# A change to a kernel

A Trainium2 kernel in raw Bass. Each change is traced through the code before it is run; then its result is given, and at the end why.

## The inputs

From the reference program:

~~~python
kernel_name = 'mk_adaln_ffn_d1_seqx_r2_647b9e'
~~~

The reference program's inputs, by name, type and shape:

~~~text
x: float32 [32, 128, 2048]
itok_B_78_3631: int32 [32]
L0_cond_log_dt: float32 [128]
L0_cond_C: float32 [128, 64, 2]
L0_cond_log_A_real: float32 [128, 64]
L0_cond_A_imag: float32 [128, 64]
L0_cond_D: float32 [128]
L0_ffn_w_gate: float32 [1024, 2048]
L0_ffn_s_wgate: float32 [1024]
L0_ffn_w_up: float32 [1024, 2048]
L0_ffn_s_wup: float32 [1024]
L0_ffn_w_down: float32 [2048, 1024]
L0_ffn_s_wdown: float32 [2048]
L0_ffn_inv_gate: float32 [2048]
L0_ffn_inv_up: float32 [2048]
L0_ffn_inv_inter: float32 [1024]
~~~

## The kernel

This version passes the check below. Parts that the changes do not touch are left out, as marked.

~~~python
import math
import concourse.bass as bass
from concourse import mybir
from contextlib import ExitStack
F32 = mybir.dt.float32
BF16 = mybir.dt.bfloat16
F16 = mybir.dt.float16
I32 = mybir.dt.int32
U8 = mybir.dt.uint8
ALU = mybir.AluOpType
ACT = mybir.ActivationFunctionType
AX = mybir.AxisListType
B, H, L = 32, 128, 2048
INNER = 1024
P = 128
NB = L // P
CPG = P // B
GROUPS = H // CPG
COLS = NB * B
MODES = 64
SUPER = 2 * P
STATES = L // SUPER - 1
SCOLS = STATES * B
STEPS = 3
SPLITS = ((0, 6), (1, 5), (2, 4), (4, 7))
KIN = INNER // P
QMAX = 127.0
ROUND = 1.5 * 2.0 ** 23
KSCALE = 128.0
LIMIT = 10.0
PAD = P
KROW = PAD + SUPER
NPOW = 11
LOG_C, NC_E = 5, 32
NC_F = SUPER // NC_E
ROUND_H = 512 // NC_E
K_ROUNDS = H // ROUND_H
GROW_H = 88
FIRST_H = 2 * CPG
W_P1, W_P2, W_LAM, W_E1, W_E2, W_ALL = 0, 5, 10, 16, 24, 32
TWO_PI = 2.0 * math.pi
C1 = 6.28125
C2 = 0.0019350051879882812
C3 = TWO_PI - C1 - C2
LN2_HI = 0.693359375
LN2_LO = math.log(2.0) - LN2_HI
def program(nc, x_tok, x_conv, lens, log_dt, c_ri, log_ar, a_im, d_row, w_gate, s_gate, w_up, s_up,
            w_down, s_down, inv_gate, inv_up, inv_inter, out):
    ctx = ExitStack()
    with ctx:
        def sb(name, shape, dt):
            return ctx.enter_context(nc.sbuf_tensor(name, shape, dt))
        def ps(name, shape, dt):
            return ctx.enter_context(nc.psum_tensor(name, shape, dt))
        def sem(name):
            return ctx.enter_context(nc.semaphore(name))
        kpad = nc.dram_tensor("kpad", (H, 2, KROW), F16, kind="Internal")
        z_dram = nc.dram_tensor("z_dram", (P, H * NC_E), F32, kind="Internal")
        e_dram = nc.dram_tensor("e_dram", (P, H * 2 * NC_F), F32, kind="Internal")
        lam_dram = nc.dram_tensor("lam_dram", (P, GROUPS, 2 * 2 * STEPS * CPG), F16, kind="Internal")
        wg = sb("wg", [P, NB, INNER], BF16)
        wu = sb("wu", [P, NB, INNER], BF16)
        wd = sb("wd", [P, KIN, L], BF16)
# ... lines 64 to 75 left out
        tab_c = sb("tab_c", [P, CPG, 2, SUPER], F16)
        zs = sb("zs", [P, 2, CPG, NC_E], F32)
        es = sb("es", [P, CPG, 2, NC_F], F32)
        lam_s = sb("lam_s", [P, 2, STEPS, CPG, 2], F16)
        lam = sb("lam", [P, 2, STEPS, CPG, 2, MODES], F16)
        d32 = tab_b[:, :, :, :].rearrange("p a b c -> p (a b c)").bitcast(F32).rearrange(
            "p (h a c) -> p h a c", h=CPG, a=NC_F)
# ... lines 83 to 94 left out
        amax = sb("amax", [P, 2], F32)
# ... lines 96 to 108 left out
        room = wd[:, :, :].rearrange("p a b -> p (a b)").bitcast(F32)
        z_all = room.rearrange("p (f h c) -> p f h c", f=2, h=H)
        grow_t = xs[:, :, :].rearrange("p f (h c) -> p f h c", h=H)
        grow_s = inv_gu[:, 1, :].rearrange("p (f h c) -> p f h c", f=2, h=H)
        win = xs[:, :, :].rearrange("p f l -> p (f l)").rearrange("p (w k n) -> p w k n", k=2, n=MODES)
        win_f = xo[:, 0:L // 2].rearrange("p (w k n) -> p w k n", k=2, n=MODES)
        z32 = xo[:, L // 2:L].rearrange("p (a r n) -> p a r n", r=2, n=MODES)
        e_all = inv_gu[:, 0, :].rearrange("p (h e a) -> p h e a", e=2, a=NC_F)
        zb = sw_d[:, 0:2 * (NPOW + 1) * MODES].rearrange("p (k r n) -> p k r n", r=2, n=MODES)
        nz = NPOW * MODES
# ... lines 119 to 122 left out
        pw_a, pw_w, pw_m, pw_q = (room[:, k * nz:(k + 1) * nz] for k in range(4))
        zt_p = qf[:, 0:10 * H].rearrange("p (w h) -> p w h", h=H)
        zt_f = qTf[:, 0:NC_F * H].rearrange("p (w h) -> p w h", h=H)
        t_pool = [v[:, 512 * k:512 * k + 512].rearrange("p (a n) -> p a n", n=MODES)
                  for v in (inv_i, sw_g) for k in range(2)]
        uf = u[:, :, :, :].rearrange("p a b c -> p (a b c)").bitcast(F32)
        cin = uf[:, 0:2 * MODES].rearrange("p (n r) -> p n r", r=2)
        ar = uf[:, 128:192]
        ai = uf[:, 192:256]
        sm = [uf[:, 256 + 64 * k:320 + 64 * k] for k in range(14)]
        ea = uf[:, 1200:1265]
        len_t = uf[:, 1280:1280 + B].bitcast(I32)
        root = uf[:, 1320:1320 + 2 * MODES].rearrange("p (r n) -> p r n", r=2)
        tbf = tab_t[:, :, :, :].rearrange("p a b c -> p (a b c)")
        identf = tbf[:, 0:256].bitcast(F32)
        drow = tbf[0:1, 256:512].bitcast(F32)
        lam16 = tbf[:, 512:2048].rearrange("p (g k) -> p g k", g=GROUPS)
        zero = tab_c[:, 0, :, 0:PAD]
        k_st = xs[:, :, :].rearrange("p f l -> p (f l)").bitcast(F16).rearrange("p (g h c) -> p g h c", g=2, h=H)
        iota_t = xc[:, :].bitcast(I32)
        y_ps = ps("y_ps", [P, 2, COLS], F32)
        s_ps = ps("s_ps", [P, CPG, 256], F32)
        tp_ps = ps("tp_ps", [P, 2, 1024], BF16)
        mm_ps = ps("mm_ps", [P, 2, 512], F32)
        mm_bf = mm_ps[:, :, :].rearrange("p a b -> p (a b)").bitcast(BF16).rearrange("p (a b) -> p a b", a=2)
        s_flat = s_ps[:, :, :].rearrange("p a b -> p (a b)")
        s_bf = s_flat.bitcast(BF16).rearrange("p (a b) -> p a b", a=2)
        s_16 = s_flat.bitcast(F16)
        k_ps = [y_ps[:, 0, :], y_ps[:, 1, :], mm_ps[:, 0, :], mm_ps[:, 1, :]]
        turn_ps = [mm_ps[:, 0, :], mm_ps[:, 1, :], y_ps[:, 0, :], y_ps[:, 1, :], s_flat[:, 0:512],
                   s_flat[:, 512:1024], mm_ps[:, 0, :], mm_ps[:, 1, :], y_ps[:, 0, :], y_ps[:, 1, :]]
        par_in = sem("par_in")
# ... lines 155 to 163 left out
        prep = sem("prep")
# ... lines 165 to 179 left out
        turned = sem("turned")
        moved_p = sem("moved_p")
        moved_e = sem("moved_e")
        moved_f = sem("moved_f")
        lam16_ready = sem("lam16_ready")
        lam_out = sem("lam_out")
        z_ready = sem("z_ready")
# ... lines 187 to 197 left out
        zs_in = sem("zs_in")
        d_step = sem("d_step")
        d_ready = sem("d_ready")
        c_hi = sem("c_hi")
        c_lo = sem("c_lo")
# ... lines 203 to 244 left out
        def is_int(i):
            return isinstance(i, int)
        def parts(i):
            if not is_int(i):
                return True, True, True, True
            return i < GROUPS, i + 1 < GROUPS, 1 <= i <= GROUPS, i >= 2
        def iterations(engine, one):
            for i in range(3):
                one(i)
            with engine.Fori(3, GROUPS - 1) as i:
                one(i)
            for i in range(GROUPS - 1, GROUPS + 2):
                one(i)
        def grow(engine, then, ready, hs):
            m = hs.stop - hs.start
            for k in range(LOG_C):
                n = 2 ** k
                lo, hi = slice(0, n), slice(n, 2 * n)
                room = grow_s if k < LOG_C - 1 else grow_t
                p1 = zt_p[:, k, hs].unsqueeze(2).to_broadcast([P, m, n])
                p2 = zt_p[:, LOG_C + k, hs].unsqueeze(2).to_broadcast([P, m, n])
                if k == LOG_C - 1:
                    engine.wait_ge(turned, 10)
                for f in range(2):
                    engine.tensor_tensor(out=z_all[:, f, hs, hi], in0=z_all[:, f, hs, lo], in1=p1, op=ALU.mult)
                    last = engine.tensor_tensor(out=room[:, f, hs, lo], in0=z_all[:, 1 - f, hs, lo], in1=p2,
                                                op=ALU.mult)
                then(last)
                engine.tensor_tensor(out=z_all[:, 0, hs, hi], in0=z_all[:, 0, hs, hi], in1=room[:, 0, hs, lo],
                                     op=ALU.add)
                last = engine.tensor_tensor(out=z_all[:, 1, hs, hi], in0=z_all[:, 1, hs, hi], in1=room[:, 1, hs, lo],
                                            op=ALU.subtract)
                if k < LOG_C - 1:
                    then(last)
            last.then_inc(ready, 1)
        @block.sync
        def _(sp):
            sp.dma_start(ea[:, 0:1], log_dt.rearrange("(h o) -> h o", o=1)).then_inc(par_in, 16)
            sp.dma_start(ea[:, 1:1 + MODES], log_ar).then_inc(par_in, 16)
            sp.dma_start(ai, a_im).then_inc(par_in, 16)
            sp.dma_start(cin, c_ri).then_inc(par_in, 16)
            sp.dma_start(drow, d_row.rearrange("(o h) -> o h", o=1)).then_inc(drow_in, 16)
            sp.dma_start(len_t, lens.partition_broadcast(P)).then_inc(len_in, 16)
            sp.wait_ge(zero_set, 1)
            sp.dma_start(kp[:, :, 0:PAD], zero).then_inc(zero_out, 16)
            sp.wait_ge(lam16_ready, 2)
            sp.dma_start(ld, lam16).then_inc(lam_out, 16)
            sp.wait_ge(we_ready, 1)
            sp.wait_ge(wf_ready, 1)
            for row, src in ((inv_i, inv_inter), (sw_g, s_gate), (sw_u, s_up), (sw_d, s_down)):
                sp.dma_start(row[:, :], src.partition_broadcast(P)).then_inc(tab_in, 16)
            sp.wait_ge(moved_e, 4)
            sp.dma_start(ed, e_all.rearrange("p h e a -> p (h e a)")).then_inc(e_out, 16)
            sp.wait_ge(z_ready, 2)
            za = z_all[:, 0, :, :].rearrange("p h c -> p (h c)")
            sp.dma_start(zd[:, 0:FIRST_H * NC_E], za[:, 0:FIRST_H * NC_E]).then_inc(z_out, 16)
            sp.wait_ge(mask_ready, 1)
            def load_x(g, c):
                if not (is_int(g) and g == 0 and c == 0):
                    if c == 0:
                        sp.wait_ge(u_lo, CPG * g - 1)
                    elif c == 2:
                        sp.wait_ge(u_lo, CPG * g + 1)
                    elif not (is_int(g) and g < 2):
                        sp.wait_ge(qT_done, 4 * g - 6)
                    elif g == 1:
                        sp.wait_ge(u_lo, CPG)
                sp.dma_start(x_at[c], x_conv[CPG * g + c, :, :]).then_inc(x_in[c], 16)
            def load_t(g):
                sp.dma_start(tab_t[:, :, :, :].rearrange("p a b c -> p (a b) c"),
                             bass.AP(kpad, 1 + g * (CPG * 2 * KROW), [[1, P], [KROW, 2 * CPG], [1, SUPER]])
                             ).then_inc(tt_in, 16)
            def load_z(g):
                for rows, f, p0 in ((slice(0, P), 0, 0), (slice(0, 64), 1, 64), (slice(64, P), 1, 0)):
                    sp.dma_start(zs[rows, f, :, :].rearrange("p h c -> p (h c)"),
                                 bass.AP(z_dram, g * (CPG * NC_E) + p0 * H * NC_E,
                                         [[H * NC_E, rows.stop - rows.start], [1, CPG * NC_E]])).then_inc(zs_in, 16)
                sp.dma_start(es[:, :, :, :].rearrange("p h e a -> p (h e a)"),
                             bass.AP(e_dram, g * (CPG * 2 * NC_F), [[2 * H * NC_F, P], [1, CPG * 2 * NC_F]])
                             ).then_inc(zs_in, 16)
            def load_lam(g):
                sp.dma_start(lam_s[:, :, :, :, :].rearrange("p a b c d -> p (a b c d)"), ld[:, g, :]).then_inc(ls_in, 16)
            def one(i):
                conv, state, gu, down = parts(i)
                if down:
                    if not (is_int(i) and i == 2):
                        sp.wait_ge(o_out, 16 * (i - 2))
                    sp.dma_start(xo[:, :], x_tok[i - 2, :, :]).then_inc(xo_in, 16)
                if state:
                    load_x(i + 1, 0)
                    load_x(i + 1, 1)
                    load_x(i + 1, 3)
                    load_x(i + 1, 2)
                    if down:
                        sp.wait_ge(dn_done, 4 * (i - 2) + 4)
                    else:
                        sp.wait_ge(conv_done, CPG * i + 4)
                    load_t(i + 1)
                    if not (is_int(i) and i + 2 >= GROUPS):
                        sp.wait_ge(d_step, 2 * (i + 2))
                        load_z(i + 2)
                        sp.wait_ge(lam_ready, 2 * STEPS * (i + 2))
                        load_lam(i + 2)
                if down:
                    sp.wait_ge(o_ready, 4 * (i - 2) + 4)
                    sp.dma_start(out[i - 2, :, :], xo[:, :]).then_inc(o_out, 16)
            for c in (0, 1, 3):
                load_x(0, c)
            sp.wait_ge(z_out, 16)
            sp.wait_ge(e_out, 16)
            load_z(0)
            sp.wait_ge(lam_out, 16)
            load_lam(0)
            for row, src in ((inv_gu[:, 0, :], inv_gate), (inv_gu[:, 1, :], inv_up)):
                sp.dma_start(row, src.partition_broadcast(P)).then_inc(tab_in, 16)
            for t in range(0, K_ROUNDS, 2):
                sp.wait_ge(k_hi, t + 2)
                sp.wait_ge(k_lo, t + 2)
                rows = slice(ROUND_H * t, ROUND_H * t + 2 * ROUND_H)
                for g in range(2):
                    sp.dma_start(kp[rows, g, PAD:KROW].rearrange("h (a c) -> a h c", c=NC_E),
                                 k_st[0:NC_F, g, rows, :]).then_inc(k_out[min(t, 1)], 16)
            sp.wait_ge(k_out[0], 32)
            sp.wait_ge(zero_out, 16)
            load_t(0)
            load_x(0, 2)
            sp.dma_start(zd[:, FIRST_H * NC_E:H * NC_E], za[:, FIRST_H * NC_E:H * NC_E]).then_inc(z_rest, 16)
            sp.wait_ge(d_step, 2)
            load_z(1)
            sp.wait_ge(lam_ready, 2 * STEPS)
            load_lam(1)
            sp.wait_ge(z_rest, 16)
            sp.wait_ge(k_out[1], 32 * (K_ROUNDS // 2 - 1))
# ... lines 378 to 385 left out
        def _(pool):
# ... lines 387 to 402 left out
            def turn(ins):
                step[0] += 1
                ins.then_inc(angle, 1)
                pool.wait_ge(angle, step[0])
# ... lines 407 to 418 left out
            for k in range(0, NB, 4):
                for w, src in ((wg, w_gate), (wu, w_up)):
                    pool.dma_start(w[:, k:k + 4, :], src[k:k + 4, :, :].rearrange("k p n -> p k n")).then_inc(w_in, 16)
            parts_done = [0]
            def turn_c(ins):
                parts_done[0] += 1
                ins.then_inc(cplx, 1)
                pool.wait_ge(cplx, parts_done[0])
            def product(dst_r, dst_i, a_r, a_i, b_r, b_i, m):
                t0, t1, t2, t3 = (t[:, 0:m, :] for t in t_pool)
                pool.tensor_tensor(out=t0, in0=a_r, in1=b_r, op=ALU.mult)
                pool.tensor_tensor(out=t1, in0=a_i, in1=b_i, op=ALU.mult)
                pool.tensor_tensor(out=t2, in0=a_r, in1=b_i, op=ALU.mult)
                turn_c(pool.tensor_tensor(out=t3, in0=a_i, in1=b_r, op=ALU.mult))
                pool.tensor_tensor(out=dst_r, in0=t0, in1=t1, op=ALU.subtract)
                turn_c(pool.tensor_tensor(out=dst_i, in0=t2, in1=t3, op=ALU.add))
# ... lines 435 to 452 left out
            pool.wait_ge(z_one, 1)
            grow(pool, turn_c, z_ready, slice(GROW_H, H))
            def make_d(g, first):
                pool.wait_ge(zs_in, 64 * g + 64)
                if not first:
                    pool.wait_ge(s_done, CPG * g)
                for f, dst in ((0, d32), (1, d32b)):
                    if f and not first:
                        pool.wait_ge(step_done, STEPS * g)
                    pool.tensor_tensor(out=dst, in0=zs[:, f, :, :].unsqueeze(2).to_broadcast([P, CPG, NC_F, NC_E]),
                                       in1=es[:, :, f, :].unsqueeze(3).to_broadcast([P, CPG, NC_F, NC_E]),
                                       op=ALU.mult).then_inc(d_step, 1)
                pool.wait_ge(d_step, 2 * g + 2)
                pool.tensor_tensor(out=d32, in0=d32, in1=d32b, op=ALU.add).then_inc(d_ready, 1)
            def low_part(g, c):
                pool.wait_ge(u_hi, CPG * g + c + 1)
                pool.tensor_tensor(out=u[:, c, 1, :], in0=x_at[c], in1=u[:, c, 0, :], op=ALU.subtract).then_inc(u_lo, 1)
            def rotation(g, j, v):
                if j == 0 and v == 0:
                    pool.wait_ge(ls_in, 16 * g + 16)
                    pool.wait_ge(d_ready, g + 1)
                pool.tensor_tensor(
                    out=lam[:, v, j, :, :, :].rearrange("p c f n -> p (c f) n"),
                    in0=i64[:, :].unsqueeze(1).to_broadcast([P, 2 * CPG, MODES]),
                    in1=lam_s[:, v, j, :, :].rearrange("p c f -> p (c f)").unsqueeze(2).to_broadcast(
                        [P, 2 * CPG, MODES]), op=ALU.mult).then_inc(lam_ready, 1)
            def group(g, first=False):
                if first:
                    low_part(g, 0)
                make_d(g, first)
                for c in range(CPG):
                    if c or not first:
                        low_part(g, c)
                    rotation(g, c // 2, c % 2)
                for v in range(2):
                    rotation(g, 2, v)
            group(0, True)
            pool.wait_ge(z_rest, 16)
            pool.wait_ge(k_done, K_ROUNDS)
            for k in range(0, KIN, 2):
                pool.dma_start(wd[:, k:k + 2, :], w_down[k:k + 2, :, :].rearrange("k p n -> p k n")).then_inc(wd_in, 16)
            with pool.Fori(1, GROUPS) as g:
                group(g)
        @block.scalar
        def _(act):
            act.wait_ge(id_step, 10)
            act.wait_ge(angle, 14)
            act.activation(pw_m, pw_a, ACT.Abs).then_inc(abs_ready, 1)
            act.activation(pw_w, pw_a, ACT.Sin).then_inc(sin_done, 1)
            act.wait_ge(abs_ready, 1)
            act.activation(pw_m, pw_m, ACT.Sin, scale=-1.0, bias=halfpi[:, 0:1]).then_inc(sin_done, 1)
            for n in range(2):
                act.wait_ge(m_ready, n + 1)
                act.activation(sm[11 + n], sm[10], ACT.Sqrt).then_inc(m_root, 1)
            act.wait_ge(wf_raw, 1)
            act.activation(win_f[:, :, 1, :], win_f[:, :, 1, :], ACT.Copy, scale=-1.0).then_inc(wf_ready, 1)
            act.wait_ge(we_raw, 1)
            act.activation(win[:, W_E1:W_E2, 1, :], win[:, W_E1:W_E2, 0, :], ACT.Copy).then_inc(we_ready, 1)
            act.activation(win[:, W_E2:W_ALL, 0, :], win[:, W_E2:W_ALL, 1, :], ACT.Copy, scale=-1.0).then_inc(we_ready, 1)
            for t in (8, 9):
                act.wait_ge(turned, t - 3)
                act.activation(zt_f[:, 4 * (t - 8):4 * (t - 8) + 4, :], turn_ps[t].rearrange("p (w h) -> p w h", h=H),
                               ACT.Copy).then_inc(moved_f, 1)
            for t in range(4, 8):
                act.wait_ge(turned, t + 3)
                e, a = (t - 4) // 2, 4 * (t % 2)
                act.activation(e_all[:, :, e, a:a + 4].rearrange("p h a -> p a h"),
                               turn_ps[t].rearrange("p (a h) -> p a h", h=H), ACT.Copy).then_inc(moved_e, 1)
            def high_c(g):
                act.wait_ge(d_ready, g + 1)
                if is_int(g) and g == 0:
                    act.wait_ge(zero_out, 16)
                else:
                    act.wait_ge(conv_done, CPG * g)
                act.activation(tab_c[:, :, 0, :], d32.rearrange("p h a c -> p h (a c)"), ACT.Copy).then_inc(c_hi, 1)
            def turned_b(g):
                for n in range(2):
                    act.wait_ge(bT_done, 2 * g + n + 1)
                    act.activation(tab_b[:, 2 * n:2 * n + 2, :, :].rearrange("p a b c -> p (a b c)"),
                                   s_16[:, 1024 * n:1024 * n + 1024], ACT.Copy).then_inc(tb_ready, 1)
            def high_part(g, c, first=False):
                act.wait_ge(x_in[c], 16 * (g + 1) if c % 2 else 32 * g + 16 + 8 * c)
                if not first:
                    act.wait_ge(conv_done, CPG * g - CPG + c + 1)
                act.activation(u[:, c, 0, :], x_at[c], ACT.Copy).then_inc(u_hi, 1)
            def high_states(g, n):
                a, b = SPLITS[n]
                if n == 0:
                    act.wait_ge(s_done, CPG * g + CPG)
                    if not is_int(g) or g > 0:
                        act.wait_ge(conv_done, CPG * g)
                else:
                    act.wait_ge(step_done, STEPS * g + n)
                act.activation(xst[:, 0, :, B * a:B * b], s_ps[:, :, B * a:B * b], ACT.Copy,
                               scale=sign[:, 0:1]).then_inc(x_hi, 1)
            def one(i):
# ... lines 549 to 552 left out
                if down:
                    act.wait_ge(ti_ready, i - 1)
                    act.activation(qi, xsi, ACT.Copy, bias=-ROUND).then_inc(qi_ready, 1)
                    act.wait_ge(qiT_done, i - 1)
                    act.activation(qiT[:, :, :].rearrange("p k t -> p (k t)"), mm_bf[:, 1, :],
                                   ACT.Copy).then_inc(qiT_sb, 1)
                if state:
                    high_part(i + 1, 2)
# ... lines 561 to 566 left out
                if conv:
                    if state:
                        act.wait_ge(u_lo, CPG * i + 8)
                    act.wait_ge(t_ready, 2 * i + 1)
                    act.activation(q[:, 0, :], xs[:, 0, :], ACT.Copy, bias=-ROUND).then_inc(q_ready, 1)
                if state:
                    high_states(i + 1, 2)
# ... lines 574 to 576 left out
                if conv:
                    act.wait_ge(t_ready, 2 * i + 2)
                    act.wait_ge(yT_done, 2 * i + 2)
                    act.activation(q[:, 1, :], xs[:, 1, :], ACT.Copy, bias=-ROUND).then_inc(q_ready, 1)
                if state:
                    high_states(i + 1, 3)
# ... lines 583 to 585 left out
                if conv:
                    for n in range(4):
                        act.wait_ge(qT_done, 4 * i + n + 1)
                        bank = tp_ps[:, n, :] if n < 2 else s_bf[:, n - 2, :]
                        act.activation(qT[:, n // 2, 8 * (n % 2):8 * (n % 2) + 8, :].rearrange("p k t -> p (k t)"),
                                       bank, ACT.Copy).then_inc(qT_sb, 1)
            act.wait_ge(zb_ready, 1)
            act.wait_ge(r_ready, 1)
            for t in range(K_ROUNDS):
# ... lines 595 to 597 left out
                act.activation(k_st[0:NC_F, 0, ROUND_H * t:ROUND_H * t + ROUND_H, :].rearrange("p h c -> p (h c)"),
                               k_ps[t % len(k_ps)][0:NC_F, :], ACT.Copy).then_inc(k_hi, 1)
            high_part(0, 1, True)
            high_c(0)
# ... lines 602 to 608 left out
        def _(dve):
            steps = [0]
            def then(ins):
                steps[0] += 1
                ins.then_inc(prep, 1)
                dve.wait_ge(prep, steps[0])
# ... lines 615 to 644 left out
            then(dve.tensor_tensor(out=zb[:, 0:NPOW, 1, :], in0=mk, in1=sk, op=ALU.mult))
            dve.memset(amax[:, :], 0.0).then_inc(zb_ready, 1)
            zr, zi = zb[:, 0:LOG_C, 0, :], zb[:, 0:LOG_C, 1, :]
            for r in range(2):
# ... lines 649 to 653 left out
            dve.tensor_copy(wl[:, :, 1, 0, :], zb[:, 8:8 + STEPS, 1, :])
            dve.tensor_scalar(wl[:, :, 1, 1, :], zb[:, 8:8 + STEPS, 0, :], -1.0, None, ALU.mult).then_inc(wp_ready, 1)
            zr0, zi0 = zb[:, 0, 0, :], zb[:, 0, 1, :]
            c0, c1 = cin[:, :, 0], cin[:, :, 1]
# ... lines 658 to 660 left out
            def product(dst_r, dst_i, a_r, a_i, b_r, b_i, w0, w1, w2, w3):
                dve.tensor_tensor(out=w0, in0=a_r, in1=b_r, op=ALU.mult)
                dve.tensor_tensor(out=w1, in0=a_i, in1=b_i, op=ALU.mult)
                dve.tensor_tensor(out=w2, in0=a_r, in1=b_i, op=ALU.mult)
                then(dve.tensor_tensor(out=w3, in0=a_i, in1=b_r, op=ALU.mult))
                dve.tensor_tensor(out=dst_r, in0=w0, in1=w1, op=ALU.subtract)
                then(dve.tensor_tensor(out=dst_i, in0=w2, in1=w3, op=ALU.add))
# ... lines 668 to 679 left out
            then(dve.scalar_tensor_tensor(out=gi, in0=t0, scalar=2.0 * KSCALE, in1=den, op0=ALU.mult, op1=ALU.mult))
            dve.memset(amax[:, :], 0.0).then_inc(g_ready, 1)
            gzr, gzi = sm[8], sm[9]
            product(gzr, gzi, gr, gi, zr0, zi0, *sm[0:4])
# ... lines 684 to 687 left out
            def newton(x):
                then(dve.tensor_scalar(x, x, 1e-18, None, ALU.max))
                then(dve.reciprocal(t1, x))
                then(dve.tensor_tensor(out=t1, in0=t1, in1=arg, op=ALU.mult))
                then(dve.tensor_tensor(out=x, in0=x, in1=t1, op=ALU.add))
                then(dve.tensor_scalar(x, x, 0.5, None, ALU.mult))
# ... lines 694 to 704 left out
            dve.tensor_scalar(pos, gzr, 0.0, None, ALU.is_ge)
            then(dve.scalar_tensor_tensor(out=rb, in0=gzi, scalar=0.5, in1=t1, op0=ALU.mult, op1=ALU.mult))
            then(dve.tensor_tensor(out=rd, in0=ra, in1=rb, op=ALU.subtract))
            then(dve.tensor_tensor(out=rd, in0=rd, in1=pos, op=ALU.mult))
            dve.tensor_tensor(out=root[:, 0, :], in0=rb, in1=rd, op=ALU.add)
            then(dve.tensor_tensor(out=root[:, 1, :], in0=ra, in1=rd, op=ALU.subtract))
            dve.memset(amax[:, :], 0.0).then_inc(r_ready, 1)
            dve.wait_ge(iota_set, 1)
            dve.wait_ge(len_in, 16)
            dve.tensor_tensor(out=mask[:, :].rearrange("p (i b) -> p i b", b=B),
                              in0=iota_t.rearrange("p (i b) -> p i b", b=B),
                              in1=len_t.unsqueeze(1).to_broadcast([P, NB, B]), op=ALU.is_lt).then_inc(mask_ready, 1)
            for t in range(4):
                dve.wait_ge(turned, t + 1)
                src = turn_ps[t].rearrange("p (w h) -> p w h", h=H)
                lo, hi = 4 * t, min(4 * t + 4, W_LAM)
                if hi > lo:
                    last = dve.tensor_copy(zt_p[:, lo:hi, :], src[:, 0:hi - lo, :])
                if t < 2:
                    last.then_inc(moved_p, 1)
            lv = lam16.rearrange("p g (v j c f) -> p v j f g c", v=2, j=STEPS, f=2)
            def entry(k):
                at = 4 * 2 + 2 + k
                return turn_ps[at // 4][:, P * (at % 4):P * (at % 4) + P].rearrange("p (g c) -> p g c", c=CPG)
            for k in range(2 * STEPS):
                last = dve.tensor_copy(lv[:, 0, k // 2, k % 2, :, :], entry(k))
            last.then_inc(lam16_ready, 1)
            dve.wait_ge(lam16_ready, 1)
            for k in range(2 * STEPS):
                j, f = k // 2, k % 2
                last = dve.tensor_tensor(out=lv[:, 1, j, f, :, :], in0=entry(k), in1=lv[:, 0, j, f, :, :],
                                         op=ALU.subtract)
            last.then_inc(lam16_ready, 1)
            dve.wait_ge(lam16_ready, 2)
            dve.memset(amax[:, :], 0.0).then_inc(moved_p, 2)
            dve.memset(z_all[0:64, 0, :, 0], 1.0)
            dve.memset(z_all[64:P, 0, :, 0], 0.0)
            dve.memset(z_all[0:64, 1, :, 0], 0.0)
            then(dve.memset(z_all[64:P, 1, :, 0], 1.0))
            dve.memset(amax[:, :], 0.0).then_inc(z_one, 1)
            grow(dve, then, z_ready, slice(0, GROW_H))
            def low_k(t):
                hs = slice(ROUND_H * t, ROUND_H * t + ROUND_H)
                dve.wait_ge(k_hi, t + 1)
                dve.tensor_tensor(out=k_st[0:NC_F, 1, hs, :].rearrange("p h c -> p (h c)"),
                                  in0=k_ps[t % len(k_ps)][0:NC_F, :],
                                  in1=k_st[0:NC_F, 0, hs, :].rearrange("p h c -> p (h c)"),
                                  op=ALU.subtract).then_inc(k_lo, 1)
            dve.wait_ge(drow_in, 16)
            then(dve.tensor_scalar(drow, drow, KSCALE, None, ALU.mult))
            for t in range(K_ROUNDS):
                bank, hs = k_ps[t % len(k_ps)], slice(ROUND_H * t, ROUND_H * t + ROUND_H)
                dve.wait_ge(k_done, t + 1)
                first = bank[0:1, :].rearrange("p (h c) -> p h c", c=NC_E)[:, :, 0]
                dve.tensor_tensor(out=first, in0=first, in1=drow[:, hs], op=ALU.add).then_inc(k_fixed, 1)
                if t:
                    low_k(t - 1)
            low_k(K_ROUNDS - 1)
            def low_c(g):
                dve.wait_ge(c_hi, g + 1)
                dve.tensor_tensor(out=tab_c[:, :, 1, :], in0=d32.rearrange("p h a c -> p h (a c)"),
                                  in1=tab_c[:, :, 0, :], op=ALU.subtract).then_inc(c_lo, 1)
            def low_states(g, n):
                a, b = SPLITS[n]
                dve.wait_ge(x_hi, 4 * g + n + 1)
                dve.scalar_tensor_tensor(out=xst[:, 1, :, B * a:B * b], in0=s_ps[:, :, B * a:B * b],
                                         scalar=sign[:, 0:1], in1=xst[:, 0, :, B * a:B * b], op0=ALU.mult,
                                         op1=ALU.subtract).then_inc(x_lo, 1)
            def y_rows(i, c):
                dve.wait_ge(conv_done, CPG * i + c + 1)
                if c == 0 and not (is_int(i) and i == 0):
                    dve.wait_ge(qT_done, 4 * i)
                dve.scalar_tensor_tensor(out=y[:, :, c, :], in0=y_ps[:, c % 2, :].rearrange("p (i b) -> p i b", b=B),
                                         scalar=1.0 / KSCALE, in1=mask[:, :].rearrange("p (i b) -> p i b", b=B),
                                         op0=ALU.mult, op1=ALU.mult).then_inc(y_ready, 1)
            def scaled(i, g):
                dve.wait_ge(yT_done, 2 * i + 2)
                dve.tensor_tensor(out=xs[:, g, :], in0=tp_ps[:, :, :].rearrange("p a b -> p (a b)"),
                                  in1=inv_gu[:, g, :], op=ALU.mult).then_inc(xs_ready, 1)
            def largest(i, g):
                dve.wait_ge(xs_ready, 2 * i + g + 1)
                dve.tensor_reduce(amax[:, g:g + 1], xs[:, g, :], axis=AX.X, op=ALU.max,
                                  apply_absolute_value=True).then_inc(amax_ready, 1)
            def rounded(i, g):
                n = 2 * i + g + 1
                dve.wait_ge(amax_ready, n)
                dve.tensor_scalar(sc[:, g:g + 1], amax[:, g:g + 1], 1.0 / QMAX, 1e-8, ALU.mult,
                                  ALU.max).then_inc(sc_ready, 1)
                dve.wait_ge(sc_ready, n)
                dve.reciprocal(rs[:, g:g + 1], sc[:, g:g + 1]).then_inc(rs_ready, 1)
                dve.wait_ge(rs_ready, n)
                dve.tensor_scalar(xs[:, g, :], xs[:, g, :], rs[:, g:g + 1], ROUND, ALU.mult,
                                  ALU.add).then_inc(t_ready, 1)
            def result(o, n):
                part = slice(512 * n, 512 * n + 512)
                if n == 0:
                    dve.wait_ge(xo_in, 16 * o + 16)
                dve.wait_ge(dn_done, 4 * o + n + 1)
                dve.scalar_tensor_tensor(out=mm_ps[:, n % 2, :], in0=mm_ps[:, n % 2, :], scalar=sc_i[:, 0:1],
                                         in1=sw_d[:, part], op0=ALU.mult, op1=ALU.mult).then_inc(o_scaled, 1)
                dve.wait_ge(o_scaled, 4 * o + n + 1)
                dve.tensor_tensor(out=xo[:, part], in0=mm_ps[:, n % 2, :], in1=xo[:, part],
                                  op=ALU.add).then_inc(o_ready, 1)
            def gate(m, n):
                part = slice(512 * n, 512 * n + 512)
                dve.wait_ge(gu_done, 4 * m + 2 * n + 1)
                dve.scalar_tensor_tensor(out=hgate[:, part], in0=mm_ps[:, 0, :], scalar=sc_old[:, 0:1],
                                         in1=sw_g[:, part], op0=ALU.mult, op1=ALU.mult).then_inc(g_scaled, 1)
            def up(m, n):
                part = slice(512 * n, 512 * n + 512)
                dve.wait_ge(gu_done, 4 * m + 2 * n + 2)
                dve.scalar_tensor_tensor(out=hup[:, part], in0=mm_ps[:, 1, :], scalar=sc_old[:, 1:2],
                                         in1=sw_u[:, part], op0=ALU.mult, op1=ALU.mult).then_inc(u_scaled, 1)
            def inner_a(m):
                dve.wait_ge(silu_done, 2 * m + 2)
                dve.wait_ge(u_scaled, 2 * m + 2)
                dve.tensor_tensor(out=hgate, in0=hgate, in1=hup, op=ALU.mult).then_inc(in_step, 1)
                dve.wait_ge(in_step, 6 * m + 1)
                dve.tensor_scalar(hb, hgate, LIMIT, -LIMIT, ALU.min, ALU.max).then_inc(in_step, 1)
                dve.wait_ge(in_step, 6 * m + 2)
                dve.tensor_tensor(out=xsi, in0=hb, in1=inv_i[:, :], op=ALU.mult).then_inc(in_step, 1)
            def one(i):
                conv, state, gu, down = parts(i)
                if conv:
                    y_rows(i, 0)
                if down:
                    dve.wait_ge(in_step, 6 * (i - 2) + 3)
                    dve.tensor_reduce(amax_i[:, :], xsi, axis=AX.X, op=ALU.max,
                                      apply_absolute_value=True).then_inc(in_step, 1)
                if conv:
                    y_rows(i, 1)
                if down:
# ... lines 837 to 841 left out
                    dve.wait_ge(in_step, 6 * m + 6)
                    dve.tensor_scalar(xsi, xsi, rs_i[:, 0:1], ROUND, ALU.mult, ALU.add).then_inc(ti_ready, 1)
                if conv:
                    y_rows(i, 2)
                    y_rows(i, 3)
                if gu:
                    dve.wait_ge(sc_ready, 2 * i)
                    dve.tensor_copy(sc_old[:, :], sc[:, :]).then_inc(so_ready, 1)
                if conv:
                    if down:
                        dve.wait_ge(qiT_done, i - 1)
                    scaled(i, 0)
                if state:
                    low_c(i + 1)
                if down:
                    result(i - 2, 0)
                    result(i - 2, 1)
                if conv:
                    scaled(i, 1)
                if down:
                    result(i - 2, 2)
                    result(i - 2, 3)
                if conv:
                    largest(i, 0)
                if state:
                    low_states(i + 1, 0)
                if conv:
                    rounded(i, 0)
                if state:
                    low_states(i + 1, 1)
                if conv:
                    largest(i, 1)
                if gu:
                    if conv:
                        dve.wait_ge(q_ready, 2 * i + 1)
                    dve.wait_ge(so_ready, i)
                    gate(i - 1, 0)
                if conv:
                    rounded(i, 1)
                if state:
                    low_states(i + 1, 2)
                if gu:
                    up(i - 1, 0)
                    gate(i - 1, 1)
                if state:
                    low_states(i + 1, 3)
                if gu:
                    up(i - 1, 1)
                    inner_a(i - 1)
            low_c(0)
            for n in range(4):
                low_states(0, n)
            dve.wait_ge(tab_in, 16 * 6)
            dve.wait_ge(k_out[0], 32)
            dve.wait_ge(k_out[1], 32 * (K_ROUNDS // 2 - 1))
            for i in range(2):
                one(i)
            one(2)
            with dve.Fori(3, GROUPS - 1) as i:
                one(i)
            for i in range(GROUPS - 1, GROUPS + 2):
                one(i)
        @block.tensor
        def _(pe):
            def turn(t, src):
                for k in range(4):
                    last = pe.transpose(turn_ps[t][:, P * k:P * k + P], src[:, k, :, :].rearrange("p k n -> p (k n)"),
                                        identf)
                last.then_inc(turned, 1)
            pe.wait_ge(id_step, 10)
            pe.wait_ge(wp_ready, 1)
            for t in range(4):
                turn(t, win[:, 4 * t:4 * t + 4, :, :])
            pe.wait_ge(wf_ready, 1)
            pe.wait_ge(moved_p, 4)
            for t in (8, 9):
                turn(t, win_f[:, 4 * (t - 8):4 * (t - 8) + 4, :, :])
            pe.wait_ge(we_ready, 2)
            for t in range(4, 8):
                turn(t, win[:, 4 * t:4 * t + 4, :, :])
            pe.wait_ge(moved_f, 2)
            pe.wait_ge(moved_e, 4)
            pe.wait_ge(z_ready, 2)
            for t in range(K_ROUNDS):
                if t >= len(k_ps):
                    pe.wait_ge(k_lo, t - len(k_ps) + 1)
                for k in range(ROUND_H):
                    h = ROUND_H * t + k
                    last = pe.matmul(k_ps[t % len(k_ps)][0:NC_F, NC_E * k:NC_E * k + NC_E], zt_f[:, :, h],
                                     z_all[:, 0, h, :], start=True, stop=True)
                last.then_inc(k_done, 1)
            pe.wait_ge(k_lo, K_ROUNDS)
            PARTS = ((0, 0), (0, 1), (1, 0))
            def blocks(ap, first, count):
                return ap.rearrange("p (k f b) -> p k f b", f=2, b=B)[:, first // 2:first // 2 + count, first % 2, :]
            def turn_b(g):
                pe.wait_ge(c_lo, g + 1)
                if not (is_int(g) and g < 2):
                    pe.wait_ge(qT_sb, 4 * g - 4)
                if not (is_int(g) and g == 0):
                    pe.wait_ge(x_lo, 4 * g)
                for c in range(CPG):
                    for w in range(2):
                        for odd in range(2):
                            at = SUPER * (2 * c + w) + P * odd
                            last = pe.transpose(s_16[:, at:at + P], tab_c[:, c, w, P * (1 - odd):P * (1 - odd) + P],
                                                ident16[:, :])
                    if c % 2:
                        last.then_inc(bT_done, 1)
            def states(g, c):
                pe.wait_ge(tb_ready, 2 * g + c // 2 + 1)
                pe.wait_ge(u_hi, CPG * g + c + 1)
                pe.wait_ge(u_lo, CPG * g + c + 1)
                for odd in range(2):
                    for w, v in PARTS:
                        last = pe.matmul(s_ps[:, c, 0:SCOLS].rearrange("p (k b) -> p k b", b=B),
                                         tab_b[:, c, w, P * odd:P * odd + P], blocks(u[:, c, v, :], odd, STATES),
                                         start=(c % 2 == 0 and odd == 0 and w == 0 and v == 0),
                                         stop=(odd == 1 and w == 1), skip_group_check=True)
                last.then_inc(s_done, 1)
            def double(g, n):
                pe.wait_ge(lam_ready, 2 * (STEPS * g + n + 1))
                pe.wait_ge(x_lo, 4 * g + n + 1)
                d = 2 ** n
                for c in range(CPG):
                    for w, v in PARTS:
                        last = pe.matmul(s_ps[:, c, B * d:SCOLS], lam[:, w, n, c, :, :].rearrange("p f n -> p (f n)"),
                                         xst[:, v, c, 0:SCOLS - B * d], start=False, stop=(w == 1),
                                         skip_group_check=True)
                last.then_inc(step_done, 1)
            def convolve(i, c):
                s = c % 2
                if c == 0:
                    pe.wait_ge(tt_in, 16 * i + 16)
                    pe.wait_ge(c_lo, i + 1)
                    pe.wait_ge(x_hi, 4 * i + 4)
                    pe.wait_ge(x_lo, 4 * i + 4)
# ... lines 979 to 992 left out
            def one(i):
# ... lines 994 to 997 left out
                if down:
# ... lines 999 to 1001 left out
                    last.then_inc(qiT_done, 1)
                if conv:
                    pe.wait_ge(y_ready, CPG * i + 4)
                    if not (is_int(i) and i == 0):
                        pe.wait_ge(qT_sb, 4 * i)
                    for half in range(2):
# ... lines 1008 to 1012 left out
                if down:
                    pe.wait_ge(qiT_sb, i - 1)
                if is_int(i) and i == 2:
                    pe.wait_ge(wd_in, 16 * (KIN // 2))
                for n in range(4):
                    if down:
                        if n >= 2:
                            pe.wait_ge(o_ready, 4 * (i - 2) + n - 1)
                        for k in range(KIN):
                            last = pe.matmul(mm_ps[:, n % 2, :], qiT[:, k, :], wd[:, k, 512 * n:512 * n + 512],
                                             start=(k == 0), stop=(k == KIN - 1))
                        last.then_inc(dn_done, 1)
                    if state and n == 1:
                        turn_b(i + 1)
                    if state and n == 3:
                        for c in range(CPG):
                            states(i + 1, c)
                if gu:
                    pe.wait_ge(qT_sb, 4 * i)
                    if is_int(i) and i == 1:
                        pe.wait_ge(w_in, 16 * 2 * (NB // 4))
                for n in range(4):
                    if gu:
                        if n < 2 and down:
                            pe.wait_ge(o_ready, 4 * (i - 2) + n + 3)
                        if n == 2:
# ... lines 1039 to 1046 left out
                        last.then_inc(gu_done, 1)
                    if state and n < STEPS:
                        double(i + 1, n)
                if conv:
                    for n in range(4):
                        if n == 0:
# ... lines 1053 to 1068 left out
def kernel(x, itok_B_78_3631, L0_cond_log_dt, L0_cond_C, L0_cond_log_A_real, L0_cond_A_imag, L0_cond_D,
# ... lines 1070 to 1087 left out
    args = {k: nc.dram_tensor(k, a.shape, mybir.dt.from_np(a.dtype), kind="ExternalInput").ap()
            for k, a in data.items()}
    out = nc.dram_tensor("out", (GROUPS, P, L), F32, kind="ExternalOutput").ap()
# ... lines 1091 to 1095 left out
~~~

## The check

Each version is built for the chip and then run in the instruction-level simulator with its race detector on. The run must end, and the outputs must be finite and agree with the reference within bounds. A version can fail by a data race, a semaphore race, a deadlock, NaN or inf, wrong values, a read of memory that it has not written, or a refusal by the build. The simulator fills memory that was never written with NaN and refuses most reads of bytes that still belong to an earlier tile.

## Change 1, to the kernel above

~~~diff
--- before.py
+++ after.py
@@ -35,7 +35,7 @@
 NC_F = SUPER // NC_E
 ROUND_H = 512 // NC_E
 K_ROUNDS = H // ROUND_H
-GROW_H = 88
+GROW_H = 90
 FIRST_H = 2 * CPG
 W_P1, W_P2, W_LAM, W_E1, W_E2, W_ALL = 0, 5, 10, 16, 24, 32
 TWO_PI = 2.0 * math.pi
@@ -137,6 +137,7 @@
         identf = tbf[:, 0:256].bitcast(F32)
         drow = tbf[0:1, 256:512].bitcast(F32)
         lam16 = tbf[:, 512:2048].rearrange("p (g k) -> p g k", g=GROUPS)
+        lam_parts = lam16.rearrange("p g (v j c f) -> p v j f g c", v=2, j=STEPS, f=2)
         zero = tab_c[:, 0, :, 0:PAD]
         k_st = xs[:, :, :].rearrange("p f l -> p (f l)").bitcast(F16).rearrange("p (g h c) -> p g h c", g=2, h=H)
         iota_t = xc[:, :].bitcast(I32)
@@ -277,6 +278,9 @@
                 if k < LOG_C - 1:
                     then(last)
             last.then_inc(ready, 1)
+        def entry(k):
+            at = W_LAM + k
+            return turn_ps[at // 4][:, P * (at % 4):P * (at % 4) + P].rearrange("p (g c) -> p g c", c=CPG)
         @block.sync
         def _(sp):
             sp.dma_start(ea[:, 0:1], log_dt.rearrange("(h o) -> h o", o=1)).then_inc(par_in, 16)
@@ -350,11 +354,11 @@
                     sp.dma_start(out[i - 2, :, :], xo[:, :]).then_inc(o_out, 16)
             for c in (0, 1, 3):
                 load_x(0, c)
+            sp.wait_ge(lam_out, 16)
+            load_lam(0)
             sp.wait_ge(z_out, 16)
             sp.wait_ge(e_out, 16)
-            load_z(0)
-            sp.wait_ge(lam_out, 16)
-            load_lam(0)
+            sp.wait_ge(zs_in, 64)
             for row, src in ((inv_gu[:, 0, :], inv_gate), (inv_gu[:, 1, :], inv_up)):
                 sp.dma_start(row, src.partition_broadcast(P)).then_inc(tab_in, 16)
             for t in range(0, K_ROUNDS, 2):
@@ -476,16 +480,28 @@
                     in0=i64[:, :].unsqueeze(1).to_broadcast([P, 2 * CPG, MODES]),
                     in1=lam_s[:, v, j, :, :].rearrange("p c f -> p (c f)").unsqueeze(2).to_broadcast(
                         [P, 2 * CPG, MODES]), op=ALU.mult).then_inc(lam_ready, 1)
+            def low_c(g):
+                pool.wait_ge(c_hi, g + 1)
+                pool.tensor_tensor(out=tab_c[:, :, 1, :], in0=d32.rearrange("p h a c -> p h (a c)"),
+                                   in1=tab_c[:, :, 0, :], op=ALU.subtract).then_inc(c_lo, 1)
             def group(g, first=False):
                 if first:
                     low_part(g, 0)
                 make_d(g, first)
-                for c in range(CPG):
-                    if c or not first:
-                        low_part(g, c)
-                    rotation(g, c // 2, c % 2)
-                for v in range(2):
-                    rotation(g, 2, v)
+                if first:
+                    low_c(g)
+                else:
+                    low_part(g, 0)
+                rotation(g, 0, 0)
+                low_part(g, 1)
+                rotation(g, 0, 1)
+                low_part(g, 2)
+                low_part(g, 3)
+                if not first:
+                    low_c(g)
+                for j in range(1, STEPS):
+                    for v in range(2):
+                        rotation(g, j, v)
             group(0, True)
             pool.wait_ge(z_rest, 16)
             pool.wait_ge(k_done, K_ROUNDS)
@@ -501,9 +517,19 @@
             act.activation(pw_w, pw_a, ACT.Sin).then_inc(sin_done, 1)
             act.wait_ge(abs_ready, 1)
             act.activation(pw_m, pw_m, ACT.Sin, scale=-1.0, bias=halfpi[:, 0:1]).then_inc(sin_done, 1)
+            for t in range(3):
+                act.wait_ge(turned, t + 1)
+                n = min(4, W_LAM - 4 * t)
+                act.activation(zt_p[:, 4 * t:4 * t + n, :], turn_ps[t][:, 0:P * n].rearrange("p (w h) -> p w h", h=H),
+                               ACT.Copy).then_inc(moved_p, 1)
             for n in range(2):
                 act.wait_ge(m_ready, n + 1)
                 act.activation(sm[11 + n], sm[10], ACT.Sqrt).then_inc(m_root, 1)
+                if n == 0:
+                    act.wait_ge(turned, 4)
+                    for k in range(2 * STEPS):
+                        last = act.activation(lam_parts[:, 0, k // 2, k % 2, :, :], entry(k), ACT.Copy)
+                    last.then_inc(lam16_ready, 1)
             act.wait_ge(wf_raw, 1)
             act.activation(win_f[:, :, 1, :], win_f[:, :, 1, :], ACT.Copy, scale=-1.0).then_inc(wf_ready, 1)
             act.wait_ge(we_raw, 1)
@@ -714,35 +740,22 @@
             dve.tensor_tensor(out=mask[:, :].rearrange("p (i b) -> p i b", b=B),
                               in0=iota_t.rearrange("p (i b) -> p i b", b=B),
                               in1=len_t.unsqueeze(1).to_broadcast([P, NB, B]), op=ALU.is_lt).then_inc(mask_ready, 1)
-            for t in range(4):
-                dve.wait_ge(turned, t + 1)
-                src = turn_ps[t].rearrange("p (w h) -> p w h", h=H)
-                lo, hi = 4 * t, min(4 * t + 4, W_LAM)
-                if hi > lo:
-                    last = dve.tensor_copy(zt_p[:, lo:hi, :], src[:, 0:hi - lo, :])
-                if t < 2:
-                    last.then_inc(moved_p, 1)
-            lv = lam16.rearrange("p g (v j c f) -> p v j f g c", v=2, j=STEPS, f=2)
-            def entry(k):
-                at = 4 * 2 + 2 + k
-                return turn_ps[at // 4][:, P * (at % 4):P * (at % 4) + P].rearrange("p (g c) -> p g c", c=CPG)
-            for k in range(2 * STEPS):
-                last = dve.tensor_copy(lv[:, 0, k // 2, k % 2, :, :], entry(k))
-            last.then_inc(lam16_ready, 1)
             dve.wait_ge(lam16_ready, 1)
             for k in range(2 * STEPS):
                 j, f = k // 2, k % 2
-                last = dve.tensor_tensor(out=lv[:, 1, j, f, :, :], in0=entry(k), in1=lv[:, 0, j, f, :, :],
+                last = dve.tensor_tensor(out=lam_parts[:, 1, j, f, :, :], in0=entry(k), in1=lam_parts[:, 0, j, f, :, :],
                                          op=ALU.subtract)
             last.then_inc(lam16_ready, 1)
-            dve.wait_ge(lam16_ready, 2)
-            dve.memset(amax[:, :], 0.0).then_inc(moved_p, 2)
+            dve.wait_ge(moved_p, 3)
             dve.memset(z_all[0:64, 0, :, 0], 1.0)
             dve.memset(z_all[64:P, 0, :, 0], 0.0)
             dve.memset(z_all[0:64, 1, :, 0], 0.0)
             then(dve.memset(z_all[64:P, 1, :, 0], 1.0))
             dve.memset(amax[:, :], 0.0).then_inc(z_one, 1)
             grow(dve, then, z_ready, slice(0, GROW_H))
+            dve.wait_ge(moved_e, 4)
+            dve.tensor_copy(zs[:, :, :, :], z_all[:, :, 0:CPG, :])
+            dve.tensor_copy(es[:, :, :, :], e_all[:, 0:CPG, :, :]).then_inc(zs_in, 64)
             def low_k(t):
                 hs = slice(ROUND_H * t, ROUND_H * t + ROUND_H)
                 dve.wait_ge(k_hi, t + 1)
@@ -760,10 +773,6 @@
                 if t:
                     low_k(t - 1)
             low_k(K_ROUNDS - 1)
-            def low_c(g):
-                dve.wait_ge(c_hi, g + 1)
-                dve.tensor_tensor(out=tab_c[:, :, 1, :], in0=d32.rearrange("p h a c -> p h (a c)"),
-                                  in1=tab_c[:, :, 0, :], op=ALU.subtract).then_inc(c_lo, 1)
             def low_states(g, n):
                 a, b = SPLITS[n]
                 dve.wait_ge(x_hi, 4 * g + n + 1)
@@ -851,8 +860,6 @@
                     if down:
                         dve.wait_ge(qiT_done, i - 1)
                     scaled(i, 0)
-                if state:
-                    low_c(i + 1)
                 if down:
                     result(i - 2, 0)
                     result(i - 2, 1)
@@ -869,14 +876,13 @@
                     rounded(i, 0)
                 if state:
                     low_states(i + 1, 1)
-                if conv:
-                    largest(i, 1)
                 if gu:
                     if conv:
                         dve.wait_ge(q_ready, 2 * i + 1)
                     dve.wait_ge(so_ready, i)
                     gate(i - 1, 0)
                 if conv:
+                    largest(i, 1)
                     rounded(i, 1)
                 if state:
                     low_states(i + 1, 2)
@@ -888,7 +894,6 @@
                 if gu:
                     up(i - 1, 1)
                     inner_a(i - 1)
-            low_c(0)
             for n in range(4):
                 low_states(0, n)
             dve.wait_ge(tab_in, 16 * 6)
@@ -913,7 +918,8 @@
             for t in range(4):
                 turn(t, win[:, 4 * t:4 * t + 4, :, :])
             pe.wait_ge(wf_ready, 1)
-            pe.wait_ge(moved_p, 4)
+            pe.wait_ge(moved_p, 3)
+            pe.wait_ge(lam16_ready, 2)
             for t in (8, 9):
                 turn(t, win_f[:, 4 * (t - 8):4 * (t - 8) + 4, :, :])
             pe.wait_ge(we_ready, 2)
@@ -1022,7 +1028,7 @@
                             last = pe.matmul(mm_ps[:, n % 2, :], qiT[:, k, :], wd[:, k, 512 * n:512 * n + 512],
                                              start=(k == 0), stop=(k == KIN - 1))
                         last.then_inc(dn_done, 1)
-                    if state and n == 1:
+                    if state and n == 2:
                         turn_b(i + 1)
                     if state and n == 3:
                         for c in range(CPG):
~~~

### Trace

1. The diff, in order.
- `GROW_H` 88 to 90: the head split of `grow` between DVE and Pool.
- `lam_parts` and `entry` become shared names over `lam16` and `turn_ps`.
- SP: `load_lam(0)` moves before the `z_out`/`e_out` waits. `load_z(0)` goes, replaced by `wait_ge(zs_in, 64)`.
- Pool: gains `low_c` (`c_hi`, `c_lo`, `d32`, `tab_c`), and `group` is reordered.
- ACT: three copies to `zt_p` with `moved_p`, and the six high `lam` copies with `lam16_ready`.
- DVE: loses those copies, waits `moved_p` 3, and after `grow` copies `z_all` to `zs` and `e_all` to `es`, with `zs_in` raised by 64.
- DVE: loses `low_c`; `largest(i, 1)` moves after `gate(i - 1, 0)`.
- PE: waits `moved_p` 3 and `lam16_ready` 2; `turn_b` moves from n == 1 to n == 2.

2. `GROW_H` = 90. DVE has heads 0..89 and Pool 90..127, which are disjoint and complete. FIRST_H = 8 lies in DVE's part. `k_st` and the matmuls wait for `z_ready` 2, so the split closes.

3. `entry`. `W_LAM + k` is 10 + k, the same as the removed `4 * 2 + 2 + k`. Entries 10 and 11 lie in `turn_ps[2]` (y_ps bank 0), 12..15 in `turn_ps[3]` (bank 1). ACT waits for `turned` 3 for t = 2 and `turned` 4 before the entries. PE rewrites those banks in turns 8 and 9, now behind `lam16_ready` 2, which DVE raises after its subtracts; that count also requires ACT's raise. Turns 6 and 7 rewrite mm_ps after `moved_p` 3. No bank conflict follows.

4. ACT widths: n = min(4, 10 - 4t) gives 4, 4, 2, so `zt_p` rows 0..9 are written. DVE waits for `moved_p` 3 before `z_one`, so both growers have their factors. Can ACT's `turned` waits hang? PE needs `wp_ready` and `id_step` 10; `wp_ready` comes on DVE before `newton`, and `m_ready` is served after the third copy. The printed order has no cycle. The earlier write to `qf` might meet a temporary in the unprinted aliases; those lines are left out.

5. SP order. `lam_out` is raised by the earlier DMA, so `load_lam(0)` can go. `inv_gu[:, 0, :]` holds `e_all`; its overwrite waits for `zs_in` 64, raised after the `es` copy, and for `e_out`. `load_z(1)` waits for `d_step` 2, which follows `zs_in` 64 on Pool. The increments by 64 and by 16 are therefore ordered.

6. The new copies. Who wrote `z_all[:, :, 0:CPG, :]`? DVE's own `grow`. At k = 4 it issues `tensor_tensor(out=z_all[:, 0, hs, hi], ...)` and the subtract into `z_all[:, 1, hs, hi]`, with hi = 16..31 and hs = 0..89. `then(last)` runs only when `k < LOG_C - 1`, so for k = 4 nothing waits. The function ends with `last.then_inc(ready, 1)`.

7. Next on DVE come `dve.wait_ge(moved_e, 4)` and `dve.tensor_copy(zs[:, :, :, :], z_all[:, :, 0:CPG, :])`. This copy reads columns 16..31 of heads 0..3 for both f, exactly bytes just written. Does `moved_e` order them? It is raised by ACT after `turned` 7..10, which come from PE. PE's turns wait for `wf_ready`, `moved_p`, `lam16_ready` and `we_ready`; its `z_ready` wait stands after them. So `moved_e` can reach 4 before the last DVE writes complete, and it carries no knowledge of them. DVE has no wait on `z_ready` in between, and its last `then` covers only the products before the add.

8. Does the DVE queue itself order them? The Trainium skill states that the drain between Vector operations does not make a same-engine read after write safe: a copy of the tail of a tile that the previous operation wrote was measured stale without a semaphore. Here the subtract directly precedes the copy among datapath instructions. The pair is unordered in every run, whatever the timing. The rest of DVE's code waits on its own results, as in `largest` on `xs_ready` and `rounded` on `sc_ready`. Previously SP waited for `z_ready` 2 and went through DRAM, so the removed path carried the missing wait.

9. Values. The removed load filled `zs` f = 1 from `z_all[:, 0]` with partition halves exchanged; the copy takes `z_all[:, 1]`. For the upper half, seed (0, 1) grows to (Im, Re) with p2 = Im, matching the old value Re. For the lower half, seed (1, 0) grows to f = 1 of -Im if p2 = Im there, against the old +Im. If the factor's sign differs in that half, they agree. The lines filling `win` for W_P2 are left out, so this remains a possible second fault.

10. `low_c` on Pool. Operands are SBUF only, so the engine allows them. For g = 0 it waits for `c_hi` 1; ACT's `high_c(0)` waits for `d_ready` 1, raised by `make_d(0)` before it. ACT reaches it after the K rounds, driven by PE and DVE, neither of which needs Pool past `z_ready`. Pool's `k_done` wait follows `group(0)`. SP's `lam_ready` 6 is later served.

11. For g >= 1, `low_c` waits for `c_hi` g + 1 after `low_part(g, 3)`. PE's `turn_b(i + 1)` waits for `c_lo`, then `states` for `tb_ready`. The next `make_d` rewrites `d32` after `s_done`, which lies behind `c_lo`. ACT's exact positions for `high_c` and `high_part(…, 3)` are left out; the printed waits give no cycle.

12. `largest(i, 1)` still precedes `rounded(i, 1)` and waits for `xs_ready` 2i + 2, raised by `scaled(i, 1)`. With `turn_b` at n = 2, PE meets `o_ready` 4(i-2)+1 first; DVE's `result(i - 2, 0)` needs `dn_done` and no longer has `low_c` ahead of it. Both close.

13. Weighing: step 7 is met on every schedule, in the prologue, before any output could be compared. Step 9 may make values wrong as well but rests on unprinted lines and shows only at the end. The forecast is a data race on `z_all` between the last writes of DVE's `grow` and the new copy to `zs`.

Verdict before the run: it fails with a data race (chance of passing: 6 in 100).

### Result

The version failed with a data race.

~~~text
RaceCondition: Single-core race (core 0)
READ(wd) without proper synchronization with prior op WRITE(wd) which is DVE instruction #141, but this READ is only synchronized with DVE instructions through #140.
Prior Instruction I-1130 : DVE TensorTensor wait:S[prep]>=81 out=[dt.float32@wd_set+16:[[8192, 128], [32, 90], [1, 16]]] in=[dt.float32@wd_set+16:[[8192, 128], [32, 90], [1, 16]], dt.float32@xs_set:[[4096, 128], [1, 1440]]] op=AluOpType.add 
Current Instruction I-1133 : DVE TensorCopy wait:S[moved_e]>=4 out=[dt.float32@zs_set:[[256, 128], [1, 256]]] in=[dt.float32@wd_set:[[8192, 128], [4096, 2], [1, 128]]] 
~~~

## Trying a fix

Steps 6 to 8 found it: DVE #141 (I-1130) is `grow`'s k = 4 add, and I-1133 is the copy to `zs`, after `moved_e` 4. A `z_ready` 2 wait supplies completion. Step 9's sign question is closed by copying exchanged halves of `z_all[:, 0]`, as `load_z` does.

~~~diff
--- before.py
+++ after.py
@@ -755,5 +755,8 @@
             grow(dve, then, z_ready, slice(0, GROW_H))
             dve.wait_ge(moved_e, 4)
-            dve.tensor_copy(zs[:, :, :, :], z_all[:, :, 0:CPG, :])
+            dve.wait_ge(z_ready, 2)
+            dve.tensor_copy(zs[:, 0, :, :], z_all[:, 0, 0:CPG, :])
+            dve.tensor_copy(zs[0:64, 1, :, :], z_all[64:P, 0, 0:CPG, :])
+            dve.tensor_copy(zs[64:P, 1, :, :], z_all[0:64, 0, 0:CPG, :])
             dve.tensor_copy(es[:, :, :, :], e_all[:, 0:CPG, :, :]).then_inc(zs_in, 64)
             def low_k(t):
~~~

Both growers raise `z_ready` from their last subtracts, and Pool's part needs nothing later from DVE, so the wait orders the add without a cycle. The half copies reproduce the removed load whatever sign the `W_P2` factors have. New risk: copies whose input and output start at different partitions might be refused. Left-out aliases behind the earlier ACT copies to `zt_p`, and ACT's order around `low_c`, remain the larger doubt. Chance of passing: 77 in 100.

The patched version passed the check.

The run confirms that the `z_ready` 2 wait cures the race; the patched version was not run on a chip. DVE now also waits for Pool's heads, although `zs` takes only heads 0..3: one count cannot tell the raisers apart. The direct copy of f = 1 is given up for two half copies. They hold for either sign in step 9, but no printed run tests them alone or shows that they were needed.

## Why change 1 failed

The deciding rule: on the Vector engine a same-engine read after write needs a semaphore wait or an explicit drain between the two. Before the change, SP took `z_ready` 2 before storing to DRAM, and `load_z(0)` followed behind `z_out`. A count of 1 could be Pool's, so a wait on this semaphore has to ask for 2.

Chip effect is unclear, not run. For a copy of the tail of a tile, the skill measured stale bytes in the last 32 or so columns from the immediately preceding operation, and one intervening DVE operation removed them. For f = 0 the subtract stands between the add and the copy. For f = 1 the subtract is that preceding operation, but the copied heads are the first of 1440 elements in its write. The order still lacks a guarantee.

The trace in hindsight. The forecast of a data race was right, and steps 6 and 7 decided it. Step 6 is too broad where it says that `then(last)` runs only when `k < LOG_C - 1`: that holds for the call after the subtract, while the call after the products runs for every k, as the `prep` 81 wait on I-1130 shows. Step 8 leaned on the tail measurement without noting that the copied heads lie at the start of the writes, so it proves a missing guarantee, not stale data on a chip. Step 9's doubt about the sign in `win` rests on left-out lines. The patched version reads only `z_all[:, 0]` for `zs`, so its pass neither confirms nor refutes a second fault there. The unprinted places of steps 4 and 11 gave no failure in the patched version.

To carry over. When a DRAM reload is replaced by an on-chip copy, check that the copy waits for the completion of the writes that it reads, even where the same engine made them. Where several engines raise the semaphore, wait for the total of their increments, which cannot be reached without the producer.
